# A change to a kernel

A Trainium2 kernel in raw Bass. Each change is traced through the code before it is run; then its result is given, and at the end why.

## The inputs

The reference program's inputs, by name, type and shape:

~~~text
x: float32 [4, 512, 512]
ctx_1024: float32 [4, 512, 256]
mask_BxS2_bf1: bool [4, 512]
L0_xattn_Wq: float32 [128, 256]
L0_xattn_bq: float32 [128]
L0_xattn_Wk: float32 [128, 256]
L0_xattn_bk: float32 [128]
L0_ffn_gate_w: float32 [8, 512]
L0_ffn_expert_fc1: float32 [8, 352, 512]
L0_ffn_expert_fc2: float32 [8, 352, 512]
L0_ffn_expert_proj: float32 [8, 512, 352]
L0_ffn_shared_fc1: float32 [1408, 512]
L0_ffn_shared_fc2: float32 [1408, 512]
L0_ffn_shared_proj: float32 [512, 1408]
L0_ffn_shared_gate_w: float32 [1, 512]
L1_xattn_Wq: float32 [512, 2048]
L1_xattn_Wk: float32 [256, 1024]
L1_xattn_Wv: float32 [256, 1024]
L1_xattn_Wo: float32 [2048, 512]
L1_ffn_SU_ug: float32 [512]
L1_ffn_SU_dp: float32 [2048]
L1_ffn_Wscale_ug: float32 [4096]
L1_ffn_Wscale_dp: float32 [512]
L1_ffn_W_up: float32 [2048, 512]
L1_ffn_W_gate: float32 [2048, 512]
L1_ffn_W_down: float32 [512, 2048]
~~~

## The kernel

This version passes the check below. Parts that the changes do not touch are left out, as marked.

~~~python
import math
from contextlib import ExitStack
import numpy as np
import concourse.bass as bass
from concourse import mybir
F32 = mybir.dt.float32
F32R = mybir.dt.float32r
U8 = mybir.dt.uint8
I32 = mybir.dt.int32
ALU = mybir.AluOpType
ACT = mybir.ActivationFunctionType
AX = mybir.AxisListType
P = 128
B, S, C = 4, 512, 512
# ... lines 15 to 42 left out
    def __init__(self, eng, sem, n=0):
        self.eng, self.sem, self.n = eng, sem, n
# ... lines 45 to 75 left out
def ln_buffers(sb, sem, xn, R=None, xT=None):
# ... lines 77 to 84 left out
def ln_gpsimd(pool, R, shift=None):
# ... lines 86 to 88 left out
    def rstd(b):
        t = slice(TT * b, TT * b + TT)
        pool.wait_ge(R.stats_done, TT * (b + 1))
        ch.link(pool.tensor_scalar(R.veps[:, t], R.mv[:, t, 1], EPS, None, ALU.add))
# ... lines 93 to 145 left out
        sb, _, sem = scope(nc, top, "moe")
# ... lines 147 to 194 left out
    def sem(n):
        return ctx.enter_context(nc.semaphore(f"{name}_{n}"))
    return sb, ps, sem
def shared_buffers(nc, ctx, G):
    sb, _, sem = scope(nc, ctx, "moe")
# ... lines 200 to 211 left out
def split_shared_hi(act, G, j, raw, hi, loads):
    act.wait_ge(G.raw_loaded[j], 16 * loads)
    for part in range(3):
        c = slice(part * C, (part + 1) * C)
        act.activation(hi[:, c], raw[:, c], ACT.Copy).then_inc(G.w_hi, 1)
def split_shared_lo(eng, G, at, raw, hi, lo):
    for part in range(3):
        c = slice(part * C, (part + 1) * C)
        eng.wait_ge(G.w_hi, at * 3 + part + 1)
        eng.wait_ge(G.w_ready, at * 3 + part)
# ... lines 222 to 228 left out
def channel_attention(nc, io, G):
# ... lines 230 to 240 left out
    with ExitStack() as ctx:
        sb, ps, sem = scope(nc, ctx, "ca")
# ... lines 243 to 282 left out
        M = Bag()
        M.wk_loaded = sem("wk_loaded")
        M.zeros_ready = sem("zeros_ready")
        M.wk_hi = sem("wk_hi")
        M.wk_ready = sem("wk_ready")
        M.key_done = sem("key_done")
        M.key_out = sem("key_out")
        M.ident_loaded = sem("ident_loaded")
        M.small_loaded = sem("small_loaded")
        M.const_loaded = sem("const_loaded")
        M.w_hi = sem("w_hi")
        M.w_ready = sem("w_ready")
        M.ctx_hi = sem("ctx_hi")
        M.ctx_ready = sem("ctx_ready")
        M.had_ready = sem("had_ready")
        M.qk_done = sem("qk_done")
        M.qk_hi = sem("qk_hi")
        M.qk_ready = sem("qk_ready")
        M.s_done = sem("s_done")
        M.max_ready = sem("max_ready")
        M.exp_done = sem("exp_done")
        M.norm_ready = sem("norm_ready")
        M.a_turned = sem("a_turned")
        M.a_hi = sem("a_hi")
        M.a_ready = sem("a_ready")
        M.x_done = sem("x_done")
        M.x_added = sem("x_added")
        M.chain = sem("chain")
        M.wd_scaled = sem("wd_scaled")
        M.wd_hi = sem("wd_hi")
        M.wd_ready = sem("wd_ready")
        M.wd_done = sem("wd_done")
        M.wd_out = sem("wd_out")
# ... lines 316 to 329 left out
        with nc.Block() as block:
# ... lines 331 to 507 left out
            def _(dve):
# ... lines 509 to 511 left out
                def qk_low(b, js=(0, 1)):
                    for j in js:
                        dve.wait_ge(M.qk_hi, 2 * b + j + 1)
                        dve.scalar_tensor_tensor(out=qkl[b % 2][:, j, :], in0=psQ[j][:], scalar=bias[:, j:j + 1],
                                                 in1=f32(qkh[b % 2][:, j, :]), op0=ALU.add,
# ... lines 517 to 536 left out
                def add_x(t):
                    dve.wait_ge(M.x_done, t + 1)
                    dve.tensor_tensor(x[:, t, :], sum_bank(t)[:], x[:, t, :], ALU.add).then_inc(M.x_added, 1)
# ... lines 540 to 692 left out
def shared_expert(nc, io, G):
    NG, GC, LAST = 3, GROUP, 3
    XN = 2 * SUBS
    STEPS = B * GC
    COUNT_STEP, MARK_STEPS, FILL_STEPS = 7, (1, 4), (3, 6)
    LINKS = 2
    with ExitStack() as ctx:
        sb, ps, sem = scope(nc, ctx, "moe")
# ... lines 701 to 708 left out
        hhi = [sb(f"hidden_hi{i}", [P, S], F32R) for i in range(2)]
# ... lines 710 to 717 left out
        M = Bag()
        M.w_hi, M.w_ready, raw_loaded, xn_stored = G.w_hi, G.w_ready, G.raw_loaded, G.xn_stored
        M.fold_loaded = sem("fold_loaded")
        M.fold_stored = sem("fold_stored")
        M.gate_done = sem("gate_done")
        M.up_done = sem("up_done")
        M.silu_done = sem("silu_done")
        M.hidden_steps = sem("hidden_steps")
        M.hidden_ready = sem("hidden_ready")
        M.hidden_free = sem("hidden_free")
        M.y_added = sem("y_added")
        M.const_loaded = sem("const_loaded")
        M.stored = sem("stored")
        M.prep = sem("prep")
        M.prep_pool = sem("prep_pool")
        M.prep_pe = sem("prep_pe")
        M.prep_act = sem("prep_act")
# ... lines 735 to 779 left out
        M.routed = sem("routed")
        M.counted = sem("counted")
        M.route_chain = sem("route_chain")
        M.counts_ready = sem("counts_ready")
        M.hot_ready = sem("hot_ready")
        M.table_summed = sem("table_summed")
        M.table_taken = sem("table_taken")
# ... lines 787 to 818 left out
        with nc.Block() as block:
# ... lines 820 to 839 left out
            def _(pool):
# ... lines 841 to 847 left out
                for k in range(C // FOLD):
# ... lines 849 to 853 left out
                    for st in range(4):
                        src = fold[st % 2][:].rearrange("p (a two b) c -> p a two (b c)", two=2, b=1 << st)
                        dst = fold[1 - st % 2][:].rearrange("p (a two b) c -> p a two (b c)", two=2, b=1 << st)
                        pool.tensor_tensor(dst[:, :, 0, :], src[:, :, 0, :], src[:, :, 1, :], ALU.add).then_inc(M.prep_pool, 1)
# ... lines 858 to 867 left out
            def _(act):
# ... lines 869 to 889 left out
                def body(g, gc, which):
                    for s in range(B * gc):
# ... lines 892 to 899 left out
                        act.wait_ge(M.hidden_ready, g * STEPS + s + 1)
# ... lines 901 to 923 left out
            def _(dve):
                def split_lo(g, j):
                    for part in range(3):
                        c = slice(part * C, (part + 1) * C)
                        dve.wait_ge(M.w_hi, (g * GC + j) * 3 + part + 1)
# ... lines 929 to 931 left out
                dve.tensor_tensor(x[:, NT - 1, :], G.last_sum[:], x[:, NT - 1, :], ALU.add).then_inc(M.y_added, 1)
                dve.sem_inc(M.hidden_ready, 2)
# ... lines 934 to 936 left out
                def rank_experts(q):
# ... lines 938 to 948 left out
                    rt.link(dve.tensor_tensor(beats[:], beats[:], ties[:], ALU.add))
                    rt.link(dve.reduce_sum(rank[:, t, :], beats[:], axis=AX.X))
                def choose():
# ... lines 952 to 955 left out
                    dve.tensor_tensor(chosen[:], first[0][:], first[1][:], ALU.add).then_inc(M.routed, 1)
# ... lines 957 to 962 left out
                def place_tiles():
# ... lines 964 to 966 left out
                    rt.link(dve.tensor_scalar(load[:], load[:], float(P - 1), None, ALU.add))
# ... lines 968 to 973 left out
                    rt.link(dve.scalar_tensor_tensor(out=odd[:], in0=big, scalar=-float(SUBS), in1=small,
                                                     op0=ALU.mult, op1=ALU.add))
                    rt.link(dve.reduce_sum(odds, odd[:], axis=AX.X))
                    rt.link(dve.tensor_scalar(odds, odds, SMALLS + 0.5, None, ALU.is_gt))
                    rt.link(dve.tensor_tensor(big[:, E - 1:E], big[:, E - 1:E], odds, ALU.add))
                    before(start[:, 0, :], big)
                    rt.link(dve.tensor_tensor(end[:, 0, :], start[:, 0, :], big, ALU.add))
# ... lines 981 to 983 left out
                    rt.link(dve.scalar_tensor_tensor(out=small, in0=whole[:], scalar=-float(SUBS), in1=small,
                                                     op0=ALU.mult, op1=ALU.add))
                    rt.link(dve.tensor_scalar(small, small, 0.0, None, ALU.max))
                    before(start[:, 1, :], small)
                    rt.link(dve.tensor_scalar(start[:, 1, :], start[:, 1, :], float(BIGS), None, ALU.add))
                    rt.link(dve.tensor_tensor(end[:, 1, :], start[:, 1, :], small, ALU.add))
                def place_slots():
# ... lines 991 to 999 left out
                    rt.link(dve.tensor_scalar(start[:, 1, :], start[:, 1, :], float(P), float(BIGS * (SLOTS - P)), ALU.mult, ALU.add))
                    rt.link(dve.tensor_tensor(start[:, 1, :], start[:, 1, :], whole[:], ALU.subtract))
                    rt.link(dve.tensor_tensor(start[:, 1, :], start[:, 1, :], start[:, 0, :], ALU.subtract))
                    rt.link(dve.tensor_tensor(slot[:], slot[:], start[:, 0, :].unsqueeze(1).broadcast_to([P, NT, E]), ALU.add))
                    rt.link(dve.tensor_tensor(later[:], later[:], start[:, 1, :].unsqueeze(1).broadcast_to([P, NT, E]), ALU.mult))
                    rt.link(dve.tensor_tensor(slot[:], slot[:], later[:], ALU.add))
# ... lines 1006 to 1024 left out
                def mark_rows(k):
                    for part, t in zip(at_low, (slice(0, HEAD), slice(HEAD, NT))):
                        n = t.stop - t.start
                        rt.link(dve.tensor_tensor(part, low_f[:, t].unsqueeze(2).broadcast_to([P, n, P]),
                                                  upto.unsqueeze(1).broadcast_to([P, n, P]), ALU.is_equal))
                    dve.sem_inc(M.hot_ready, 1)
                def take_table(k):
# ... lines 1032 to 1035 left out
                    else:
                        dve.wait_ge(M.table_taken, 1)
                        dve.tensor_tensor(G.slot_token[:], bank[:, 0:TABLE], table[:], ALU.add).then_inc(M.table_taken, 1)
# ... lines 1039 to 1068 left out
                ch.link(dve.tensor_tensor(fold2[:], ident[0:2 * RG, 0:RG], ident[0:2 * RG, RG:2 * RG], ALU.add))
# ... lines 1070 to 1082 left out
                def body(g, gc, which):
                    def add_x(b):
                        dve.wait_ge(M.hidden_free, g * STEPS + (b + 1) * gc + 2)
                        for lt in range(TT):
# ... lines 1087 to 1089 left out
                            ins = dve.scalar_tensor_tensor(out=x[:, t, :], in0=psY[lt][:], scalar=sig[:, t:t + 1],
                                                           in1=x[:, t, :], op0=ALU.mult, op1=ALU.add)
                            ins.then_inc(M.y_added, 1)
                    for s in range(B * gc):
# ... lines 1094 to 1103 left out
                        dve.tensor_copy(hhi[s % 2][:], hid[:]).then_inc(M.hidden_steps, 1)
                        dve.wait_ge(M.hidden_steps, n + LINKS)
                        dve.tensor_tensor(hlo[s % 2][:], hid[:], f32(hhi[s % 2][:]), ALU.subtract).then_inc(M.hidden_ready, 1)
# ... lines 1107 to 1139 left out
            def _(pe):
# ... lines 1141 to 1188 left out
                def down_step(g, gc, s, which):
                    b, j = divmod(s, gc)
                    at = g * STEPS + s
                    pe.wait_ge(M.hidden_ready, at + 3)
                    if j == 0:
                        pe.wait_ge(M.y_added, (g * B + b) * TT + 1)
                    for lt in range(TT):
                        m = slice(lt * P, (lt + 1) * P)
                        last = product(pe, psY[lt][:], (hhi[s % 2][:, m], hlo[s % 2][:, m]),
# ... lines 1198 to 1275 left out
def sparse_experts(nc, io, G):
    GATE, UP, DOWN = 0, KC * F_MOE, 2 * KC * F_MOE
    widths = [min(P, F_MOE - f * P) for f in range(FCH)]
    with ExitStack() as ctx:
        sb, ps, sem = scope(nc, ctx, "ex")
# ... lines 1281 to 1289 left out
        hh = sb("hidden_hi", [P, FCH, SLOTS], F32R)
# ... lines 1291 to 1297 left out
        M = Bag()
        gu_loaded, down_loaded, rows_loaded = G.gate_up_loaded, G.down_loaded, G.rows_loaded
        y_stored = G.y_stored
        M.mask_loaded = sem("mask_loaded")
        M.second_gate_loaded = sem("second_gate_loaded")
        M.tail_added = sem("tail_added")
        M.gu_hi = sem("gate_up_hi")
        M.gu_ready = sem("gate_up_ready")
        M.down_hi = sem("down_hi")
        M.down_ready = sem("down_ready")
        M.turned = sem("turned")
        M.x_hi = sem("x_hi")
        M.x_ready = sem("x_ready")
        M.h_done = sem("h_done")
        M.silu_done = sem("silu_done")
        M.prod_done = sem("prod_done")
        M.hT_done = sem("hidden_turned")
        M.hidden_hi = sem("hidden_hi")
        M.hidden_ready = sem("hidden_ready")
        M.y_done = sem("y_done")
        M.y_copied = sem("y_copied")
# ... lines 1319 to 1343 left out
        with nc.Block() as block:
# ... lines 1345 to 1378 left out
            def _(act):
# ... lines 1380 to 1399 left out
                def hidden_high(t):
                    act.wait_ge(M.hT_done, t.smalls + 1)
                    if t.j != LAST.j:
                        act.wait_ge(M.y_done, t.subs_before)
                    act.activation(small_hidden(t)[0], psX[:, 0:FCH * P].rearrange("p (f n) -> p f n", f=FCH),
                                   ACT.Copy).then_inc(M.hidden_hi, 1)
# ... lines 1406 to 1410 left out
                def body(t, which):
# ... lines 1412 to 1417 left out
                    if t.small:
                        act.wait_ge(M.h_done, t.h_before + 1)
                        act.wait_ge(M.prod_done, t.steps_before)
                        act.activation(silu[:, 0:F_MOE], psH[0][:, 0:F_MOE], ACT.Silu).then_inc(M.silu_done, 1)
                    else:
                        for f, w in enumerate(widths):
                            act.wait_ge(M.h_done, t.h_before + f + 1)
                            if which != "first":
                                act.wait_ge(M.prod_done, t.steps_before)
# ... lines 1427 to 1438 left out
                    if t.small:
                        hidden_high(t)
# ... lines 1441 to 1450 left out
            def _(dve):
# ... lines 1452 to 1464 left out
                def hidden_low(t):
                    dve.wait_ge(M.hidden_hi, t.steps_before + 1)
                    hi, lo = small_hidden(t)
                    dve.tensor_tensor(lo, psX[:, 0:FCH * P].rearrange("p (f n) -> p f n", f=FCH),
                                      f32(hi), ALU.subtract).then_inc(M.hidden_ready, 1)
                dve.sem_inc(M.gu_ready, 2)
                dve.sem_inc(M.x_ready, SUBS)
                for lt in range(TT):
                    t = NT - TT + lt
                    dve.scalar_tensor_tensor(out=G.x[:, t, :], in0=G.last_y[lt][:], scalar=G.sig[:, t:t + 1],
                                             in1=G.x[:, t, :], op0=ALU.mult, op1=ALU.add).then_inc(M.tail_added, 1)
                turned_low(FIRST_TILE.after(1))
                split_down(FIRST_TILE)
                def body(t, which):
# ... lines 1479 to 1482 left out
                    if t.small:
                        dve.wait_ge(M.silu_done, t.steps_before + 1)
                        dve.wait_ge(M.h_done, t.h_before + 2)
                        dve.wait_ge(M.hidden_ready, t.steps_before)
                        dve.tensor_tensor(prod[:, 0:F_MOE], psH[1][:, 0:F_MOE], silu[:, 0:F_MOE], ALU.mult).then_inc(M.prod_done, 1)
                    else:
                        for f, w in enumerate(widths):
                            dve.wait_ge(M.silu_done, t.steps_before + f + 1)
                            if which != "first":
                                dve.wait_ge(M.hidden_ready, t.steps_before)
                            dve.tensor_tensor(chunk(prod, f), psH[f][0:w, SLOTS:], chunk(silu, f), ALU.mult).then_inc(M.prod_done, 1)
# ... lines 1494 to 1500 left out
                    if t.j == LAST.j - 1:
                        dve.tensor_scalar(G.mask_bias[:], mask8[:], MASKED, -MASKED, ALU.mult, ALU.add)
                    if t.small:
                        hidden_low(t)
                    else:
                        for f, w in enumerate(widths):
                            dve.wait_ge(M.prod_done, t.steps_before + f + 1)
                            if which != "first":
                                dve.wait_ge(M.y_done, t.subs_before)
                            dve.tensor_copy(hh[0:w, f, :], chunk(prod, f)).then_inc(M.hidden_hi, 1)
                            dve.wait_ge(M.hidden_hi, t.steps_before + f + 1)
                            dve.tensor_tensor(hl[0:w, f, :], chunk(prod, f), f32(hh[0:w, f, :]), ALU.subtract).then_inc(M.hidden_ready, 1)
# ... lines 1513 to 1518 left out
            def _(pe):
# ... lines 1520 to 1526 left out
                def turn_hidden(t):
                    pe.wait_ge(M.prod_done, t.steps_before + 1)
                    pe.wait_ge(M.hidden_ready, t.steps_before)
# ... lines 1530 to 1532 left out
                def down(t, subs=None):
                    pe.wait_ge(M.hidden_ready, t.steps_before + t.steps)
# ... lines 1535 to 1544 left out
                def gate_up(t, which):
# ... lines 1546 to 1558 left out
                    for f, w in enumerate(widths):
                        if which == "first" and f == FCH - 1:
                            pe.wait_ge(M.tail_added, TT)
                        if second(t):
                            pe.wait_ge(M.prod_done, f + 1)
# ... lines 1564 to 1571 left out
                def body(t, which):
                    pe.wait_ge(M.gu_ready, t.n * 2 + 2)
                    pe.wait_ge(M.x_ready, t.subs_before + t.subs)
                    if which != "first" and not second(t):
                        pe.wait_ge(M.prod_done, t.steps_before)
# ... lines 1577 to 1618 left out
def cross_attention(nc, io, G, L):
# ... lines 1620 to 1624 left out
    with ExitStack() as ctx:
        sb, ps, sem = scope(nc, ctx, "xa")
# ... lines 1627 to 1665 left out
        M = Bag()
        kv_loaded = [sem(f"kv_loaded{i}") for i in range(2)]
        kv_stored = [sem(f"kv_stored{i}") for i in range(STAGES)]
        M.y_taken = sem("y_taken")
        M.y_chain = sem("y_chain")
        M.o_loaded = sem("o_loaded")
        M.wkv_ready = sem("wkv_ready")
        M.kv_done = sem("kv_done")
        M.kv_out = sem("kv_out")
        M.kv_hi = sem("kv_hi")
        M.kv_ready = sem("kv_ready")
        M.q_hi = sem("q_hi")
        M.q_ready = sem("q_ready")
        M.wo_hi = sem("wo_hi")
        M.wo_ready = sem("wo_ready")
        M.proj_done = sem("proj_done")
        M.proj_hi = sem("proj_hi")
        M.proj_ready = sem("proj_ready")
        M.s_done = sem("s_done")
        M.max_ready = sem("max_ready")
        M.exp_done = sem("exp_done")
        M.inv_ready = sem("inv_ready")
        M.norm_even = sem("norm_even")
        M.norm_odd = sem("norm_odd")
        M.p_turned = sem("p_turned")
        M.pt_hi = sem("pt_hi")
        M.pt_ready = sem("pt_ready")
        M.o_done = sem("o_done")
        M.x_added = sem("x_added")
        M.chain = sem("chain")
# ... lines 1696 to 1748 left out
        with nc.Block() as block:
# ... lines 1750 to 1989 left out
            def _(dve):
# ... lines 1991 to 2001 left out
                def masked_max(i, slot, b):
# ... lines 2003 to 2005 left out
                    dve.tensor_tensor_reduce(out=prob[slot][:], in0=psS[slot % 2][:], in1=maskb[:, b * S:(b + 1) * S],
                                             scale=-SCALE, scalar=3.4e38, op0=ALU.add, op1=ALU.min,
# ... lines 2008 to 2020 left out
                def add_x(pair, b, tt):
                    dve.wait_ge(M.o_done, pair * TT + tt + 1)
                    t = TT * b + tt
                    dve.tensor_tensor(x[:, t, :], psO[tt % 2][:], x[:, t, :], ALU.add).then_inc(M.x_added, 1)
                yc = Chain(dve, M.y_chain)
                def add_experts(t):
                    dve.wait_ge(y_loaded[t % RING], 32 * (t // RING + 1))
                    for k in range(2):
                        yc.link(dve.scalar_tensor_tensor(out=x[:, t, :], in0=y_rows[t % RING][k], scalar=G.weight[k][:, t:t + 1],
                                                         in1=x[:, t, :], op0=ALU.mult, op1=ALU.add))
# ... lines 2031 to 2320 left out
KEPT = 7
PAIR_BATCHES = ((0, 1), (2, 3))
FLUSH = ((10, NF - 1), (5, 10, NF - 1))
class Step:
    def __init__(self, kind, pair, j, batch):
        self.kind, self.pair, self.j, self.batch = kind, pair, j, batch
        self.tail = []
        self.pairs = self.event = 0
# ... lines 2329 to 2331 left out
def final_steps():
    steps = []
    for p, (a, b) in enumerate(PAIR_BATCHES):
        plain = 0 if p else PLAIN
        steps += [Step("plain", p, j, a) for j in range(plain)]
        kept = []
        for j in range(plain, NF):
            kept.append(len(steps))
            steps.append(Step("pair", p, j, a))
            if j in FLUSH[p] and not (plain and j == NF - 1):
                steps[-1].tail, kept = kept, []
        steps += [Step("plain", p, j, b) for j in range(plain)]
        if kept:
            steps[-1].tail = kept
    return steps
def final_events(steps):
    events = []
    for s, st in enumerate(steps):
        st.pairs = sum(r.kind == "pair" for r in steps[:s])
        st.event = len(events)
        events.append(Event(st.batch, st.j))
        for r in st.tail:
# ... lines 2354 to 2362 left out
STEPS = final_steps()
EVENTS = final_events(STEPS)
NSTEPS, NEVENTS = len(STEPS), len(EVENTS)
LAST_PLAIN = max(s for s, st in enumerate(STEPS) if st.kind == "plain")
TAILS = [r for st in STEPS for r in st.tail]
def is_pair(s):
    return s < NSTEPS and STEPS[s].kind == "pair"
def splits_before(s):
    return s + (STEPS[s].pairs if s < NSTEPS else len(TAILS))
# ... lines 2372 to 2374 left out
    sb, _, sem = scope(nc, ctx, "late")
# ... lines 2376 to 2426 left out
def row_fly(pool, L, t):
# ... lines 2428 to 2431 left out
    def butterfly(dst, src, view):
        src, dst = (v.rearrange(view, two=2, n=P) for v in (src, dst))
        pool.tensor_tensor(dst[:, :, 0, :], src[:, :, 0, :], src[:, :, 1, :], ALU.add).then_inc(L.flown, 1)
# ... lines 2435 to 2499 left out
def final_ffn(nc, io, G, L):
    with ExitStack() as ctx:
        sb, ps, sem = scope(nc, ctx, "ffn")
# ... lines 2503 to 2507 left out
        part = [sb(f"part{i}", [P, S], F32)[:] for i in range(2)]
        hhi = [sb(f"hidden_hi{i}", [P, S], F32R) for i in range(2)]
        hlo = [sb(f"hidden_lo{i}", [P, S], F32R) for i in range(2)]
        kept = [G.rows[:, i * S:(i + 1) * S] for i in range(KEPT - KEPT // 2)]
        kept += [G.wv_room[:, i * S:(i + 1) * S] for i in range(KEPT // 2)]
        part.append(G.wv_room[:, KEPT // 2 * S:(KEPT // 2 + 1) * S])
# ... lines 2514 to 2518 left out
        bank_p1 = bank_p7 = psU[1]
        bank_p2 = bank_p3 = psG[0]
        bank_p6 = bank_p4 = psU[0]
        bank_p5 = psG[1]
        X = Operands(L)
        up_s, gate_s = L.scales[:, 0, :], L.scales[:, 1, :]
        M = Bag()
        M.dn_hi = sem("down_hi")
        M.dn_ready = sem("down_ready")
        M.sums_taken = sem("sums_taken")
        M.sums_chain = sem("sums_chain")
        M.gate_done = sem("gate_done")
        M.step_done = sem("step_done")
        M.silu_done = sem("silu_done")
        M.prod_done = sem("prod_done")
        M.hidden_hi = sem("hidden_hi")
# ... lines 2535 to 2541 stand in the diff
        M.down_done = sem("down_done")
        M.y_done = sem("y_done")
        M.y_added = sem("y_added")
        M.stored = sem("stored")
        M.scaled = sem("scaled")
        M.x_hi = sem("x_hi")
        M.x_lo = sem("x_lo")
        M.t_odd = sem("t1_t2")
        M.t_even = sem("t3_t4")
        TURNS = {0: (4,), 1: (5,), 2: (6, 7), 15: (8, 9), 16: (10,), 17: (11,), 18: (12, 13), 19: (14,), 20: (15,)}
        ROTATES = {1: 2, 2: 3, 17: 4, 18: 5, 19: 6, 20: 7}
        NORMS = {1: (6,), 2: (7,), 9: (8,), 10: (9,), 16: (10, 11), 17: (12,), 18: (13,), 19: (14, 15)}
        STATS = {6: 2, 8: 3}
        X_ORDER = ("b1", "b2", "t1", "t2", "t3", "t4"), ("a1", "a2", "b2", "t1", "t2", "t3", "t4")
        SOURCE = {"a1": (X.a[0], X.raw_a[0]), "a2": (X.a[1], X.raw_a[1]), "b1": (X.b[0], X.raw_b[0]), "b2": (X.b[1], X.raw_b[1]),
                  "t1": (X.t1, X.raw_t1), "t2": (X.t2, X.raw_t2), "t3": (X.t3, X.raw_t3), "t4": (X.t4, X.raw_t4)}
# ... lines 2558 to 2564 stand in the diff
            return q * len(SUMS) + SUMS.index(name) + 1
        def pair_step(q):
            return [s for s in range(NSTEPS) if is_pair(s)][q]
        def bank_of(s, i):
            return (psG, psU)[i][s % 2]
        with nc.Block() as block:
            @block.sync
            def _(sp):
                load_down(sp, G, L, 1)
                load_gate_up(sp, io, G, L, 2)
                load_down(sp, G, L, 2)
                def store(d):
                    b, g = EVENTS[d].batch, EVENTS[d].group
                    for lt in range(TT):
# ... lines 2579 to 2584 left out
                for s, st in enumerate(STEPS):
                    if s + 3 < NSTEPS:
                        sp.wait_ge(L.gu_ready, splits_before(s + 1))
                        load_gate_up(sp, io, G, L, s + 3)
                    for d in range(st.event, st.event + 1 + len(st.tail)):
                        next_down(d)
                    if s == LAST_PLAIN + 3:
                        store(STEPS[LAST_PLAIN - PLAIN].event)
                        store(STEPS[LAST_PLAIN].event)
                store(STEPS[-1].event)
# ... lines 2595 to 2597 left out
            def _(pool):
                rstd = ln_gpsimd(pool, L.R, L.shift)
                sums = Chain(pool, M.sums_chain)
                def weight_sums(s):
                    pool.wait_ge(L.gu_ready, splits_before(s) + 1)
                    q = [final_raw(G, s)[0][:, i * 2 * P:(i + 1) * 2 * P] for i in range(4)]
                    sums.link(pool.tensor_tensor(q[3], q[2], q[3], ALU.add))
                    sums.link(pool.tensor_tensor(q[2], q[0], q[2], ALU.subtract))
                    sums.link(pool.tensor_tensor(q[0], q[3], q[0], ALU.subtract))
                    pool.tensor_tensor(q[1], q[1], q[0], ALU.subtract).then_inc(M.sums_taken, 1)
                def t3(p):
                    pool.wait_ge(M.t_odd, 2 * p + 1)
                    if p == 0:
                        pool.wait_ge(M.x_lo, x_count(p, "b1"))
                    pool.tensor_tensor(X.raw_t3, X.raw_b[1], X.raw_b[0], ALU.subtract).then_inc(M.t_even, 1)
# ... lines 2613 to 2621 stand in the diff
                    if s in STATS:
                        rstd(STATS[s])
                    for t in NORMS.get(s, ()):
                        row_fly(pool, L, t)
            @block.scalar
            def _(act):
                def split_down(d):
                    if d < NEVENTS:
                        act.wait_ge(L.dn_loaded[d % 3], 16 * (d // 3 + 1))
                        if d >= 3:
                            act.wait_ge(M.down_done, d - 2)
                        act.activation(dn_hi[d % 3][:], final_raw(G, d)[1], ACT.Copy).then_inc(M.dn_hi, 1)
                def split_gate_up(s):
                    if 2 <= s < NSTEPS:
                        act.wait_ge(M.step_done, s - 1)
                        split_gate_up_hi(act, G, L, s)
                def split_sums(s):
                    if is_pair(s):
                        act.wait_ge(M.sums_taken, STEPS[s].pairs + 1)
# ... lines 2641 to 2655 left out
                def tail_high(s, e):
                    if e < len(STEPS[s].tail):
                        r = STEPS[s].tail[e]
                        n = STEPS[r].pairs
                        act.wait_ge(M.kept_ready, n + 1)
                        if n >= 2:
                            act.wait_ge(M.down_done, STEPS[TAILS[n - 2]].read + 1)
                        act.activation(thi[n % 2], kept[n % KEPT], ACT.Copy).then_inc(M.tail_hi, 1)
                def beside(s):
                    for i, t in enumerate(TURNS.get(s, ())):
                        u_high(act, L, t, bank_of(s, i))
                    if s in ROTATES:
                        for half in range(2):
                            rot_copy(act, L, ROTATES[s], half, bank_of(s, half))
# ... lines 2670 to 2675 stand in the diff
                        act.wait_ge(M.hidden_ready, s if is_pair(s - 1) else s - 1)
                    if q:
                        act.wait_ge(M.kept_ready, q)
                    act.wait_ge(M.gate_done, s - q + 1)
                    silu(s, s % 2, psG[s % 2][:] if s else L.first_gate[:])
                split_down(0)
                act.wait_ge(M.scaled, 3)
# ... lines 2683 to 2689 stand in the diff
                            split_down(st.event)
                        if s == PLAIN - 1:
                            split_sums(s + 1)
                        beside(s - 1)
                        if s == PLAIN - 2:
                            x_high(0, "b1")
                            x_high(0, "b2")
                            x_high(0, "t1")
                        if s == PLAIN - 1:
                            x_high(0, "t2")
                        if s == LAST_PLAIN - 1:
                            x_high(1, "a1")
                            x_high(1, "a2")
                        if s == LAST_PLAIN:
                            split_sums(s + 1)
                    else:
# ... lines 2706 to 2716 stand in the diff
                            x_high(st.pair, "t4")
                        if tail:
                            tail_high(s - 1, 0)
# ... lines 2720 to 2725 stand in the diff
                    for t in NORMS.get(s, ()):
                        row_norm(act, G, L, t)
                    if s == LAST_PLAIN:
                        split_down(st.event + 1)
                        tail_high(s, 0)
                        beside(s)
                        for e in range(len(st.tail)):
                            split_down(st.event + 2 + e)
# ... lines 2734 to 2739 stand in the diff
                    split_down(STEPS[-1].event + 2 + e)
            @block.vector
            def _(dve):
                def split_down(d):
                    if d < NEVENTS:
                        dve.wait_ge(M.dn_hi, d + 1)
                        dve.tensor_tensor(dn_lo[d % 3][:], final_raw(G, d)[1], f32(dn_hi[d % 3][:]),
                                          ALU.subtract).then_inc(M.dn_ready, 1)
                def split_gate_up(s):
                    if 2 <= s < NSTEPS:
                        split_gate_up_lo(dve, G, L, s)
                def split_sums(s):
                    if is_pair(s):
# ... lines 2753 to 2769 left out
                def tail_low(s, e):
                    if e < len(STEPS[s].tail):
                        n = STEPS[STEPS[s].tail[e]].pairs
                        dve.wait_ge(M.tail_hi, n + 1)
                        dve.tensor_tensor(tlo[n % 2], kept[n % KEPT], f32(thi[n % 2]), ALU.subtract).then_inc(M.tail_ready, 1)
                def add_y(d):
                    ev = EVENTS[d]
                    if ev.stop:
                        for lt in range(TT):
                            t = TT * ev.batch + lt
                            if lt < TT - 1:
                                dve.wait_ge(M.y_done, (TT - 1) * ev.group + lt + 1)
                            else:
                                dve.wait_ge(M.down_done, d + 1)
                            dve.tensor_tensor(x[:, t, :], psY[lt][:], x[:, t, :], ALU.add).then_inc(M.y_added, 1)
                def beside(s):
                    for i, t in enumerate(TURNS.get(s, ())):
                        u_low(dve, L, t, bank_of(s, i))
                def hidden(s, n, up):
                    j, q = STEPS[s].j, STEPS[s].pairs
                    if is_pair(s):
                        dve.wait_ge(M.added, added_count(q, "up_a"))
                    else:
                        dve.wait_ge(M.step_done, s + 1)
# ... lines 2794 to 2837 stand in the diff
                    t = NT - TT + tt
                    dve.tensor_tensor(x[:, t, :], L.last_sums[tt % 2][:], x[:, t, :], ALU.add)
                ch = Chain(dve, M.scaled)
                ch.link(dve.tensor_tensor(up_s, L.tabs[:, 0, :], L.tabs[:, 2, :], ALU.mult))
                dve.tensor_scalar(gate_s, L.tabs[:, 1, :], float(C ** -0.5), None, ALU.mult).then_inc(M.scaled, 1)
                ch.n += 1
                ch.link(dve.tensor_scalar(up_s, up_s, float((C * INTER) ** -0.5), None, ALU.mult))
                split_down(0)
                for s, st in enumerate(STEPS):
                    q, opens = st.pairs, is_pair(s) and not is_pair(s - 1)
                    tail = STEPS[s - 1].tail if s and not opens else []
                    if st.kind == "plain":
                        split_gate_up(s + 1)
                        if s:
                            split_down(st.event)
# ... lines 2853 to 2856 left out
                        if s:
                            add_y(STEPS[s - 1].event)
# ... lines 2859 to 2871 left out
                    else:
                        if opens:
                            x_low(st.pair, "t3")
                        split_gate_up(s + 1)
                        gate_a(q)
                        sixth(q)
                        if not (opens and STEPS[s - 1].tail):
                            split_down(STEPS[s - 1].event + 1)
                        seventh(q)
                        if opens:
                            x_low(st.pair, "t4")
                        if tail:
                            tail_low(s - 1, 0)
                            add_y(STEPS[s - 1].event)
                        else:
                            split_sums(s + 1)
                            if opens:
                                add_y(STEPS[s].event - 1)
# ... lines 2890 to 2896 stand in the diff
                            if e == 0:
                                split_sums(s + 1)
                        if tail:
                            add_y(st.event - 1)
                    if s in STATS:
                        for t in range(STATS[s] * TT, STATS[s] * TT + TT):
                            stats(t)
                    if s == LAST_PLAIN:
                        split_down(st.event + 1)
                        tail_low(s, 0)
                        beside(s)
                        t1(1)
                        for e in range(len(st.tail)):
                            split_down(st.event + 2 + e)
# ... lines 2911 to 2915 left out
                add_y(STEPS[-1].event)
                split_down(STEPS[-1].event + 1)
                for e in range(len(STEPS[-1].tail)):
                    tail_low(NSTEPS - 1, e)
                    split_down(STEPS[-1].event + 2 + e)
                add_y(NEVENTS - 1)
            @block.tensor
            def _(pe):
# ... lines 2924 to 2928 left out
                def gate_up(s):
# ... lines 2930 to 2935 left out
                    if s >= 2:
                        pe.wait_ge(M.prod_done, s - 1)
                        beside_taken(s - 2)
                    x_of = X.b if st.batch else X.a
                    for i, done in ((0, M.gate_done), (1, M.step_done))[s == 0:]:
                        if s and is_pair(s - 1):
                            pe.wait_ge(M.added, added_count(st.pairs - 1, ("gate_b", "up_a")[i]))
# ... lines 2943 to 2948 left out
                def times(bank, w, quarter, xs):
                    for m in range(2):
                        c = slice((2 * quarter + m) * P, (2 * quarter + m + 1) * P)
                        last = product(pe, bank[:], (w[0][:, c], w[1][:, c]), (xs[0][:, m, :], xs[1][:, m, :]),
                                       m == 0, m == 1)
                    return last
                def pair_up(s, between):
                    st = STEPS[s]
                    q, p = st.pairs, st.pair
                    w, sums = (L.gu_hi[s % 2], L.gu_lo[s % 2]), (sum_hi[s % 2], sum_lo[s % 2])
                    opens = not is_pair(s - 1)
                    pe.wait_ge(L.gu_ready, splits_before(s) + 2)
                    if opens:
# ... lines 2962 to 2968 stand in the diff
                        pe.wait_ge(M.silu_done, s + q)
                    else:
                        pe.wait_ge(M.added, added_count(q - 1, "gate_b"))
                    times(bank_p2, w, 1, X.a[1]).then_inc(M.product_done, 1)
                    if opens:
                        pe.wait_ge(M.prod_done, s)
                        pe.wait_ge(M.x_lo, x_count(p, "t2"))
                    else:
                        pe.wait_ge(M.added, added_count(q - 1, "up_a"))
                    times(bank_p6, sums, 0, X.t2).then_inc(M.product_done, 1)
                    between(range(TT // 2))
                    if opens:
                        pe.wait_ge(M.x_lo, x_count(p, "t3"))
                    pe.wait_ge(M.p1_copied, q + 1)
                    times(bank_p7, sums, 2, X.t3).then_inc(M.product_done, 1)
                    between(range(TT // 2, TT))
                    pe.wait_ge(M.added, added_count(q, "gate_a"))
                    times(bank_p3, sums, 1, X.b[1]).then_inc(M.product_done, 1)
                    if opens:
                        pe.wait_ge(M.x_lo, x_count(p, "t4"))
                    pe.wait_ge(M.added, added_count(q, "p1_p6"))
                    times(bank_p4, w, 3, X.t4).then_inc(M.step_done, 1)
                def down(d, hi, lo, tiles):
                    ev = EVENTS[d]
                    pe.wait_ge(M.dn_ready, d + 1)
                    for lt in tiles:
# ... lines 2995 to 3001 left out
                        if lt == TT - 1:
                            last.then_inc(M.down_done, 1)
                def down_step(s, tiles=range(TT)):
                    pe.wait_ge(M.hidden_ready, s + 1)
                    down(STEPS[s].event, hhi[s % 2], hlo[s % 2], tiles)
                def down_kept(r, tiles=range(TT)):
                    n = STEPS[r].pairs
                    pe.wait_ge(M.tail_ready, n + 1)
                    down(STEPS[r].read, thi[n % 2], tlo[n % 2], tiles)
                def turns(s):
                    if s in TURNS:
                        pe.wait_ge(M.prod_done, s + 1)
                        for i, t in enumerate(TURNS[s]):
                            turn_row(pe, L, ident, t, bank_of(s, i))
                def rotates(s):
                    if s in ROTATES:
                        if s in TURNS:
                            pe.wait_ge(L.u_ready, TURNS[s][-1] + 1)
                        pe.wait_ge(M.prod_done, s + 1)
# ... lines 3021 to 3024 left out
                for s, st in enumerate(STEPS):
                    if s == LAST_PLAIN:
# ... lines 3027 to 3029 left out
                        for r in st.tail[:-1]:
                            down_kept(r)
                        pair_up(s + 1, lambda tiles: down_kept(st.tail[-1], tiles))
                    elif is_pair(s + 1):
                        pair_up(s + 1, lambda tiles: down_step(s, tiles))
                        for r in st.tail:
                            down_kept(r)
                    else:
                        if s + 1 < NSTEPS:
# ... lines 3039 to 3042 left out
                        for r in st.tail:
# ... lines 3044 to 3097 left out
~~~

## The check

Each version is built for the chip and then run in the instruction-level simulator with its race detector on. The run must end, and the outputs must be finite and agree with the reference within bounds. A version can fail by a data race, a semaphore race, a deadlock, NaN or inf, wrong values, a read of memory that it has not written, or a refusal by the build. The simulator fills memory that was never written with NaN and refuses most reads of bytes that still belong to an earlier tile.

## Change 1, to the kernel above

~~~diff
--- before.py
+++ after.py
@@ -2535,7 +2535,9 @@
         M.hidden_ready = sem("hidden_ready")
         M.product_done = sem("product_done")
         M.p1_copied = sem("p1_copied")
+        M.p5_copied = sem("p5_copied")
         M.added = sem("products_added")
+        M.p5_added = sem("p5_added")
         M.kept_ready = sem("kept_ready")
         M.tail_hi = sem("tail_hi")
         M.tail_ready = sem("tail_ready")
@@ -2558,7 +2560,7 @@
         def x_count(p, name):
             return p * len(X_ORDER[0]) + X_ORDER[p].index(name) + 1
         PRODUCTS = "p5", "p1", "p2", "p6", "p7", "p3"
-        SUMS = "gate_a", "p1_p6", "p1_p6_p5", "p1_p6_p7", "up_b", "gate_b", "up_a"
+        SUMS = "gate_a", "p1_p6", "p1_p6_p7", "gate_b", "up_a"
         def product_count(q, name):
             return q * len(PRODUCTS) + PRODUCTS.index(name) + 1
         def added_count(q, name):
@@ -2613,9 +2615,19 @@
                 def t4(p):
                     pool.wait_ge(M.t_odd, 2 * p + 2)
                     pool.tensor_tensor(X.raw_t4, X.raw_a[1], X.raw_t2, ALU.subtract).then_inc(M.t_even, 1)
+                def add_p5(q):
+                    pool.wait_ge(M.p5_copied, q + 1)
+                    pool.wait_ge(M.added, added_count(q, "p1_p6"))
+                    if q:
+                        pool.wait_ge(M.kept_ready, q)
+                    pool.tensor_tensor(part[2], part[0], kept[q % KEPT], ALU.add).then_inc(M.p5_added, 1)
+                    pool.wait_ge(M.added, added_count(q, "p1_p6_p7"))
+                    pool.tensor_tensor(kept[q % KEPT], part[0], kept[q % KEPT], ALU.add).then_inc(M.p5_added, 1)
                 for s in range(NSTEPS):
                     if is_pair(s + 1):
                         weight_sums(s + 1)
+                    if is_pair(s):
+                        add_p5(STEPS[s].pairs)
                     if s in (PLAIN - 1, LAST_PLAIN):
                         t3(STEPS[s + 1].pair)
                         t4(STEPS[s + 1].pair)
@@ -2670,6 +2682,10 @@
                 def silu(s, n, src):
                     j = STEPS[s].j
                     act.activation(part[n], src, ACT.Silu, scale=gate_s[:, j:j + 1]).then_inc(M.silu_done, 1)
+                def hidden_high(s):
+                    act.wait_ge(M.prod_done, s + 1)
+                    act.wait_ge(M.down_done, STEPS[s - 2].event + 1)
+                    act.activation(hhi[s % 2][:], part[1], ACT.Copy).then_inc(M.hidden_hi, 1)
                 def plain_silu(s):
                     q = STEPS[s].pairs
                     if s >= 2:
@@ -2683,7 +2699,10 @@
                 for s, st in enumerate(STEPS):
                     q, opens = st.pairs, is_pair(s) and not is_pair(s - 1)
                     tail = STEPS[s - 1].tail if s and not opens else []
+                    followed = s > 1 and is_pair(s - 1) and is_pair(s - 2) and STEPS[s - 2].tail
                     if st.kind == "plain":
+                        if s and is_pair(s - 1) and not followed:
+                            hidden_high(s - 1)
                         split_gate_up(s + 1)
                         plain_silu(s)
                         if s:
@@ -2706,11 +2725,18 @@
                         if opens:
                             x_high(st.pair, "t3")
                         split_gate_up(s + 1)
+                        if q >= KEPT:
+                            act.wait_ge(M.tail_ready, q - KEPT + 1)
+                        act.wait_ge(M.product_done, product_count(q, "p5"))
+                        act.activation(kept[q % KEPT], bank_p5[:], ACT.Copy).then_inc(M.p5_copied, 1)
+                        if not (opens or followed):
+                            hidden_high(s - 1)
+                        act.wait_ge(M.product_done, product_count(q, "p1"))
+                        if opens:
+                            act.wait_ge(M.hidden_ready, s)
+                        act.activation(part[0], bank_p1[:], ACT.Copy).then_inc(M.p1_copied, 1)
                         if not (opens and STEPS[s - 1].tail):
                             split_down(STEPS[s - 1].event + 1)
-                        act.wait_ge(M.hidden_ready, s)
-                        act.wait_ge(M.product_done, product_count(q, "p1"))
-                        act.activation(part[0], bank_p1[:], ACT.Copy).then_inc(M.p1_copied, 1)
                         act.wait_ge(M.added, added_count(q, "gate_a"))
                         silu(s, 1, part[1])
                         if opens:
@@ -2720,6 +2746,8 @@
                         split_sums(s + 1)
                         act.wait_ge(M.added, added_count(q, "gate_b"))
                         silu(s, 2, part[2])
+                        if tail:
+                            hidden_high(s)
                         for e in range(len(tail)):
                             split_down(STEPS[s - 1].event + 2 + e)
                             tail_high(s - 1, e + 1)
@@ -2734,6 +2762,7 @@
                             tail_high(s, e + 1)
                             if e < 3:
                                 x_high(1, ("b2", "t1", "t2")[e])
+                hidden_high(NSTEPS - 1)
                 split_down(STEPS[-1].event + 1)
                 for e in range(len(STEPS[-1].tail)):
                     tail_high(NSTEPS - 1, e)
@@ -2794,44 +2823,42 @@
                     dve.wait_ge(M.silu_done, s + q + 1)
                     dve.scalar_tensor_tensor(out=part[n], in0=up, scalar=up_s[:, j:j + 1],
                                              in1=part[n], op0=ALU.mult, op1=ALU.mult).then_inc(M.prod_done, 1)
-                    dve.wait_ge(M.prod_done, s + 1)
-                    if s >= 2:
-                        dve.wait_ge(M.down_done, STEPS[s - 2].event + 1)
-                    dve.tensor_copy(hhi[s % 2][:], part[n]).then_inc(M.hidden_hi, 1)
+                    if is_pair(s):
+                        keep(s)
+                    else:
+                        dve.wait_ge(M.prod_done, s + 1)
+                        if s >= 2:
+                            dve.wait_ge(M.down_done, STEPS[s - 2].event + 1)
+                        dve.tensor_copy(hhi[s % 2][:], part[n]).then_inc(M.hidden_hi, 1)
                     dve.wait_ge(M.hidden_hi, s + 1)
                     dve.tensor_tensor(hlo[s % 2][:], part[n], f32(hhi[s % 2][:]), ALU.subtract).then_inc(M.hidden_ready, 1)
                 def keep(s):
                     j, q = STEPS[s].j, STEPS[s].pairs
                     dve.wait_ge(M.silu_done, s + q + 2)
+                    dve.wait_ge(M.p5_added, 2 * q + 2)
                     tile = kept[q % KEPT]
                     dve.scalar_tensor_tensor(out=tile, in0=tile, scalar=up_s[:, j:j + 1], in1=part[2],
                                              op0=ALU.mult, op1=ALU.mult).then_inc(M.kept_ready, 1)
                 def gate_a(q):
                     dve.wait_ge(M.product_done, product_count(q, "p2"))
                     dve.wait_ge(M.p1_copied, q + 1)
+                    dve.wait_ge(M.hidden_ready, pair_step(q))
                     dve.tensor_tensor(part[1], bank_p2[:], part[0], ALU.add).then_inc(M.added, 1)
                 def sixth(q):
                     dve.wait_ge(M.product_done, product_count(q, "p6"))
                     dve.wait_ge(M.added, added_count(q, "gate_a"))
                     dve.tensor_tensor(part[0], bank_p6[:], part[0], ALU.add).then_inc(M.added, 1)
-                    if q:
-                        dve.wait_ge(M.kept_ready, q)
-                    dve.wait_ge(M.added, added_count(q, "p1_p6"))
-                    dve.tensor_tensor(part[2], bank_p5[:], part[0], ALU.add).then_inc(M.added, 1)
                 def seventh(q):
                     dve.wait_ge(M.product_done, product_count(q, "p7"))
-                    dve.wait_ge(M.added, added_count(q, "p1_p6_p5"))
+                    dve.wait_ge(M.p5_added, 2 * q + 1)
                     dve.tensor_tensor(part[0], bank_p7[:], part[0], ALU.add).then_inc(M.added, 1)
-                    if q >= KEPT:
-                        dve.wait_ge(M.tail_ready, q - KEPT + 1)
-                    dve.wait_ge(M.added, added_count(q, "p1_p6_p7"))
-                    dve.tensor_tensor(kept[q % KEPT], bank_p5[:], part[0], ALU.add).then_inc(M.added, 1)
                 def gate_b(q):
                     dve.wait_ge(M.product_done, product_count(q, "p3"))
+                    dve.wait_ge(M.p5_added, 2 * q + 1)
                     dve.tensor_tensor(part[2], bank_p3[:], part[2], ALU.add).then_inc(M.added, 1)
                 def up_a(q):
                     dve.wait_ge(M.step_done, pair_step(q) + 1)
-                    dve.wait_ge(M.added, added_count(q, "up_b"))
+                    dve.wait_ge(M.p5_added, 2 * q + 2)
                     dve.tensor_tensor(part[0], bank_p4[:], part[0], ALU.add).then_inc(M.added, 1)
                 stats, _, _ = ln_vector(dve, L.R, x, None, None)
                 for tt in range(TT - len(L.last_sums), TT):
@@ -2890,7 +2917,6 @@
                         gate_b(q)
                         up_a(q)
                         hidden(s, 1, part[0])
-                        keep(s)
                         for e in range(len(tail)):
                             split_down(STEPS[s - 1].event + 2 + e)
                             tail_low(s - 1, e + 1)
@@ -2962,7 +2988,8 @@
                         pe.wait_ge(M.prod_done, s - 1)
                         pe.wait_ge(M.x_lo, x_count(p, "t1"))
                     else:
-                        pe.wait_ge(M.added, added_count(q - 1, "up_b"))
+                        pe.wait_ge(M.p5_copied, q)
+                        pe.wait_ge(M.added, added_count(q - 1, "p1_p6_p7"))
                     times(bank_p5, sums, 3, X.t1).then_inc(M.product_done, 1)
                     times(bank_p1, w, 0, X.a[0]).then_inc(M.product_done, 1)
                     if opens:
~~~

### Trace

1. Hunks in order.
- New semaphores `p5_copied`, `p5_added`.
- `SUMS` shrinks from seven names to five.
- Pool gains `add_p5(q)`, writing `part[2]` and `kept[q % KEPT]`, called for each pair step after `weight_sums(s + 1)`.
- ACT gains `hidden_high(s)`, which writes `hhi[s % 2]` from `part[1]`, and the flag `followed`.
- ACT in a pair step copies `bank_p5` (psG[1]) into `kept`, then perhaps `hidden_high(s - 1)`, then the p1 copy into `part[0]`; `split_down` moves behind these.
- `hidden_high(s)` is added in steps with a tail, and `hidden_high(NSTEPS - 1)` after the loop.
- DVE: `keep` moves inside `hidden`; the pair branch loses its copy to `hhi`; `gate_a`, `sixth`, `seventh`, `gate_b` and `up_a` change their waits, and two adds go.
- PE: p5 waits on `p5_copied` and "p1_p6_p7".

2. Step numbers. PLAIN and NF are not printed. The tables (`TURNS` up to 20, `beside(s)` at LAST_PLAIN) suggest PLAIN 5 and NF 16. That gives pairs at s=5..15 (q=0..10), plain at 16..20, and pairs at 21..36 (q=11..26). Tails then sit on steps 10, 20, 26, 31 and 36.

3. Do the `added` counts match? DVE issues `gate_a`, `sixth`, `seventh`, `gate_b`, `up_a`, one increment each. That is the order of the new `SUMS`, five per q. For q=1, "p1_p6" is 7 and "up_a" is 10. No printed line still names "up_b" or "p1_p6_p5".

4. Is `hidden_high` issued once for every pair step?
- s=5 opens: step 4 is plain, so none is due.
- s=6..11: `followed` is false, giving 5..10.
- s=11 has tail `STEPS[10].tail`, giving 11 in its own step; at s=12 `followed` is true and nothing is repeated.
- s=13..15 give 12..14, and plain 16 gives 15.
- s=22..27 give 21..26, then 27 in its own step, 28 skips, and so on; 36 comes after the loop.

Each appears once and in rising order.

5. `hidden_hi` is now raised by two engines. Can ACT's increment meet an earlier DVE wait? `hidden_high(s)` waits `prod_done` s+1. DVE raises that only after passing `dve.wait_ge(M.hidden_hi, s)` of the step before. When a plain step follows (s=16), DVE's own copy comes after its wait for 16. The increments are totally ordered, so no semaphore race follows.

6. Follow `part[0]` for q=1, s=6. ACT's p1 copy lost `hidden_ready, s` except when opening. The old readers include `up_a`, `hidden`'s multiply and Pool. `hidden_high(5)` waits `prod_done` 6, the multiply's own increment; `up_a` before it waited `p5_added` 2, both Pool reads of q=0. For s=12 the equivalent wait, `prod_done` 12, was made inside step 11. The opening keeps `hidden_ready, s`.
Within the step, Pool reads after "p1_p6"; `seventh` overwrites after `p5_added` 2q+1; Pool reads again after "p1_p6_p7"; `up_a` overwrites after 2q+2. Every handover has a wait.

7. `part[1]`: it is now read by ACT in `hidden_high` and by DVE for `hlo`, later than before. Could `gate_a` overwrite it? Its new line `dve.wait_ge(M.hidden_ready, pair_step(q))` requires `hlo` of s-1, and that followed `hidden_hi` s. Both reads are complete.

8. `part[2]`: Pool's write waits `kept_ready, q`, so `keep` of q-1 has read it. `gate_b` waits 2q+1 before its read and write. `keep` waits the second silu. At q=0 the first user of `G.wv_room` and `G.rows` changes engine; earlier uses lie in lines left out, and none printed in this block touches them.

9. `kept`: ACT writes slot q%7. For q=7 (s=12), `tail_ready` 1 is required; step 11 issued all six tails, so this is available. For q=11 the wait is for 5, with 6 given; for q=13, for 7, with step 20's tail supplying it; for q=18 (s=28), for 12, and step 27 has given 17; for q=24 (s=34), for 18, from step 32. The `tail_ready` increment follows DVE's read, and that read waited ACT's `tail_hi`. Pool reads after `p5_copied`, rewrites in place, and `keep` waits 2q+2. This holds.

10. PSUM banks. psG[1] gets the next p5 only after `p5_copied` q, ACT's completed read. psU[1]: p7 waits `p1_copied`; the next p1 comes behind p5's new wait for "p1_p6_p7" of q-1, which covers DVE's read of p7. psG[0] and psU[0] keep "gate_a"/"gate_b" and "p1_p6"/"up_a". Turns on step 15 wait `prod_done` 16, itself behind `p5_added`. No two engines meet in a bank. Pool touches only SBUF, which matters because the Trainium skill says GPSIMD cannot access PSUM.

11. `hhi`/`hlo` reuse: `hidden_high(s)` waits `down_done` of `STEPS[s - 2].event`. `hlo` dropped its direct wait but follows `hidden_hi`, so PE's reads are covered. Every pair step has s≥5, so no negative index arises.

12. Deadlock, ordinary s=7. DVE sits in `hidden(6)` for `hidden_hi` 7. ACT reaches it after `split_gate_up(8)`, which needs `step_done` 7, and after p5. PE's p5 needs `gu_ready` from DVE's `split_gate_up(7)` and `split_sums(7)`, both issued in step 6 before `hidden(6)`. PE's first wait on `hidden_ready` 7, through `down_step(6)`, lies after p6. So ACT proceeds, and DVE follows.

13. Tail step s=11: DVE runs `split_sums(12)` only after `hidden(11)`, so p5 of step 12 cannot precede it. This would deadlock had `hidden_high(11)` waited for step 12. The line `if tail: hidden_high(s)` issues it first, after silu 2, needing only `prod_done` 12 and the `down_done` of `STEPS[9].event`, both due before step 12. `keep` before `hlo` needs silu 2, also earlier on ACT. It closes.

14. Pool order: `weight_sums(s + 1)` needs DVE's `split_gate_up(s + 1)`, issued before `gate_a`, so `seventh`'s wait on Pool is met. `row_fly` at s=9 could delay step 10's `add_p5`, but it also precedes `weight_sums(11)`, which step 10's `split_sums` needs anyway. At s=20, `t3(1)` and `t4(1)` precede `add_p5(11)` and depend on `t1(1)` and the unprinted `t2`, requested before step 21. At s=21, `x_high(…, "t3")` before p5 waits on Pool's `t3(1)` and also on DVE's `t2` and its low part of t1, all requested before step 21. The moved `split_down` for d=event(s-1)+1 still comes before DVE's `split_down`, and step s-1's down used an earlier split.

15. End: DVE in `hidden(36)` waits `hidden_hi` 37; ACT gives it directly after the loop, before the last tails. Values: up_b = p1+p6+p7+p5 and gate_b = p1+p6+p5+p3, with the same order of addition as before.

16. Weighing. No fault was found. The riskiest new access is ACT's earlier write to `part[0]` without `hidden_ready`; it is closed by `act.wait_ge(M.prod_done, s + 1)` in `hidden_high`. The tightest schedule, step 11 to 12, is closed by the `followed` handling. The remaining doubt is in unprinted lines. The forecast is a pass.

Verdict before the run: it passes the check (chance of passing: 88 in 100).

### Result

The version passed the check. It also gave the right result on a Trainium2 chip.

## Why change 1 passed

A near version failed with a data race:

~~~text
RaceCondition: Single-core race (core 0)
WRITE(ffn_part0) without proper synchronization with prior op WRITE(ffn_part0) which is DVE instruction #2881, but this WRITE is only synchronized with DVE instructions through #2880.
Prior Instruction I-16740 : DVE TensorTensor wait:S[ffn_p5_added]>=24 out=[dt.float32@ffn_part0_set:[[512, 128], [1, 512]]] in=[dt.float32@ffn_ps_up0_set:[[512, 128], [1, 512]], dt.float32@ffn_part0_set:[[512, 128], [1, 512]]] op=AluOpType.add  update:S[ffn_products_added]++1
[cut]
~~~

From that version to this one:

~~~diff
--- before.py
+++ after.py
@@ -2700,5 +2700,5 @@
                     q, opens = st.pairs, is_pair(s) and not is_pair(s - 1)
                     tail = STEPS[s - 1].tail if s and not opens else []
-                    followed = s > 1 and is_pair(s - 1) and STEPS[s - 2].tail
+                    followed = s > 1 and is_pair(s - 1) and is_pair(s - 2) and STEPS[s - 2].tail
                     if st.kind == "plain":
                         if s and is_pair(s - 1) and not followed:
~~~

The easiest place to break was ACT's p1 copy into `part[0]`. In pair steps that do not open, it lost `act.wait_ge(M.hidden_ready, s)`. Order against DVE's `up_a` and the multiply in `hidden` now comes from `act.wait_ge(M.prod_done, s + 1)` in `hidden_high`, so each pair step needs one such call before the next step's copy.

The near version lacks `is_pair(s - 2)` in `followed`. The last plain step also carries a tail. Two steps after it, `followed` became true and `hidden_high(s - 1)` was skipped. The opening step had not issued it either, because `tail` is emptied when `opens`.

The message fits. `S[ffn_p5_added]>=24` is `2 * q + 2` with q = 11, which makes instruction I-16740 the `up_a` of that opening step (step 21, with eleven pairs before it). The unordered write is likely ACT's p1 copy of step 22; the cut message does not name it. DVE's wait for `hidden_hi` would also lose its increment there; the message as shown reports only the race, so a hang is not shown.

With `is_pair(s - 2)`, step 22 calls `hidden_high(21)`, and its wait for `prod_done` 22 restores the order. The deciding rule is in the code: the order that a removed wait gave between dependent accesses must still hold on every path. The message shows one path without it.

The trace in hindsight. The forecast was right. Step 4 decided it: it enumerated `hidden_high` once per pair step and put 21 in step 22 ("s=22..27 give 21..26"), exactly the call the near version dropped. Step 6 named the wait that replaces `hidden_ready`. Step 16 called the passage from step 11 to 12 the tightest; the near version broke at 21 to 22, which step 4 had covered without quoting `is_pair(s - 2)`.



Step 2 guessed PLAIN and NF; q = 11 at the opening of the second group agrees with that guess. Step 8 rested on left-out uses of `G.rows` and `G.wv_room`, and step 14 on an unprinted `t2`. The pass settles these for the simulator, and the chip gave the right result in its run.

To carry over. When a direct wait is replaced by one inside a helper that is called conditionally, enumerate every step and check that the helper runs before each dependent write, especially where step kinds change and a tail hangs on a step of the other kind.
